# A change to a kernel

A Trainium2 kernel in raw Bass. Each change is traced through the code before it is run; then its result is given, and at the end why.

## The inputs

The reference program's inputs, by name, type and shape:

~~~text
x: float32 [4, 256, 128]
ctx_1024: float32 [4, 256, 128]
mask_Bx1xSxS2_fk1: float32 [4, 1, 256, 256]
mask_Bx1xSxS2_bf1: bool [4, 1, 256, 256]
L0_attn_w_q: float32 [128, 16, 64]
L0_attn_w_k: float32 [128, 16, 64]
L0_attn_w_v: float32 [128, 16, 64]
L0_attn_w_o: float32 [128, 16, 64]
L0_xattn_Wq: float32 [128, 128]
L0_xattn_Wk: float32 [128, 128]
L0_xattn_Wv: float32 [128, 128]
L0_ffn_rhs: float32 [128, 128]
L1_attn_in_proj_w: float32 [512, 128]
L1_attn_conv_w: float32 [256, 1, 4]
L1_attn_conv_b: float32 [256]
L1_attn_x_proj_w: float32 [40, 256]
L1_attn_dt_proj_w: float32 [256, 8]
L1_attn_dt_proj_b: float32 [256]
L1_attn_A_log: float32 [256, 16]
L1_attn_D: float32 [256]
L1_attn_out_proj_w: float32 [128, 256]
L1_attn_conv_b_w: float32 [256, 1, 4]
L1_attn_conv_b_b: float32 [256]
L1_attn_x_proj_b_w: float32 [40, 256]
L1_attn_dt_proj_b_w: float32 [256, 8]
L1_attn_dt_proj_b_b: float32 [256]
L1_attn_A_b_log: float32 [256, 16]
L1_attn_D_b: float32 [256]
L1_xattn_wq: float32 [128, 128]
L1_xattn_bq: float32 [128]
L1_xattn_wk: float32 [128, 128]
L1_xattn_bk: float32 [128]
L1_xattn_wv: float32 [128, 128]
L1_xattn_bv: float32 [128]
L1_xattn_wo: float32 [128, 128]
L1_xattn_bo: float32 [128]
L1_ffn_ln_gamma: float32 [128]
L1_ffn_ln_beta: float32 [128]
L1_ffn_fc1_q: int32 [128, 512]
L1_ffn_fc1_scales: float32 [1, 512]
L1_ffn_fc1_bias: float32 [512]
L1_ffn_fc2_q: int32 [512, 128]
L1_ffn_fc2_scales: float32 [4, 128]
L1_ffn_fc2_bias: float32 [128]
L2_attn_Wq: float32 [128, 128]
L2_attn_Wk: float32 [128, 128]
L2_attn_Wv: float32 [128, 128]
L2_attn_Wg: float32 [128, 128]
L2_attn_Wgk1: float32 [128, 16]
L2_attn_Wgk2: float32 [16, 128]
L2_attn_bgk2: float32 [128]
L2_attn_gamma: float32 [128]
L2_attn_beta: float32 [128]
L2_attn_Wout: float32 [128, 128]
L2_xattn_Wsym: float32 [1, 64]
L2_xattn_Wq: float32 [192, 128]
L2_xattn_bq: float32 [128]
L2_xattn_Wk: float32 [192, 128]
L2_xattn_bk: float32 [128]
L2_xattn_Wv: float32 [192, 128]
L2_xattn_bv: float32 [128]
L2_xattn_Wo: float32 [128, 128]
L2_xattn_bo: float32 [128]
L2_xattn_distance_scale: float32 [1]
L2_xattn_parity_strength: float32 [1]
L2_xattn_localization_length: float32 [1]
L2_ffn_router_w: float32 [8, 128]
L2_ffn_w_gate: float32 [8, 176, 128]
L2_ffn_w_up: float32 [8, 176, 128]
L2_ffn_w_down: float32 [8, 128, 176]
L3_attn_wq: float32 [128, 128]
L3_attn_bq: float32 [128]
L3_attn_wk: float32 [128, 128]
L3_attn_bk: float32 [128]
L3_attn_wv: float32 [128, 128]
L3_attn_bv: float32 [128]
L3_attn_wo: float32 [128, 128]
L3_attn_bo: float32 [128]
L3_attn_rot_cos: float32 [512, 4]
L3_attn_rot_sin: float32 [512, 4]
L3_xattn_Wq: float32 [128, 128]
L3_xattn_Wkv: float32 [16, 128]
L3_xattn_Wc: float32 [128, 128]
L3_ffn_wqkv: float32 [2, 128, 1536]
L3_ffn_q_scale: float32 [2, 64]
L3_ffn_k_scale: float32 [2, 64]
L3_ffn_wo: float32 [2, 512, 128]
L3_ffn_ln_g: float32 [2, 128]
L3_ffn_ln_b: float32 [2, 128]
L3_ffn_w1: float32 [2, 128, 682]
L3_ffn_b1: float32 [2, 682]
L3_ffn_w2: float32 [2, 341, 128]
L3_ffn_b2: float32 [2, 128]
~~~

## The kernel

This version passes the check below. Parts that the changes do not touch are left out, as marked.

~~~python
import math
from contextlib import ExitStack
import numpy as np
import concourse.bass as bass
from concourse import mybir
F32 = mybir.dt.float32
U32 = mybir.dt.uint32
U8 = mybir.dt.uint8
I32 = mybir.dt.int32
ACT = mybir.ActivationFunctionType
ALU = mybir.AluOpType
AX = mybir.AxisListType
P = 128
B = 4
S = 256
# ... lines 16 to 19 left out
LN_EXP = "natural_log_exp_and_others"
# ... lines 21 to 37 left out
        return sum(n for g, _, _, n in self.fields.values() if g == group)
# ... lines 39 to 74 left out
class Chain:
    def __init__(self, eng, sem):
        self.eng, self.sem, self.n, self.reg, self.per = eng, sem, 0, None, 0
    def link(self, ins):
        ins.then_inc(self.sem, 1)
        self.n += 1
        if self.reg is None:
            self.eng.wait_ge(self.sem, self.n)
        else:
            self.eng.wait_ge(self.sem, self.reg * self.per + self.n)
    def enter(self, reg, per):
        self.reg, self.per, self.start = reg, per, self.n
# ... lines 87 to 90 left out
def stream(K, tag, jobs, banks=8, dve_first=None, act_first=None, act_last=None, on_pool=None, on_sync=None, needs=None, pe_last=None):
# ... lines 92 to 97 left out
    with ExitStack() as stack:
        sem = Sems(nc, stack, tag)
        product_done = sem("product_done")
        taken = {"act": sem("taken_by_act"), "dve": sem("taken_by_dve")}
        block = stack.enter_context(nc.Block())
        @block.tensor
        def _(pe):
            for j, (_, rows, products, _) in enumerate(jobs):
                if j >= banks:
                    eng, n = nth[j - banks]
                    pe.wait_ge(taken[eng], n)
                for ready, value in needs.get(j, ()) if needs else ():
                    pe.wait_ge(ready, value)
                for at, n, pairs in products:
                    for k, (lhsT, rhs) in enumerate(pairs):
                        last = nc.tensor.matmul(K.bank[j % banks][0:rows, at:at + n], lhsT, rhs,
                                                start=(k == 0), stop=(k == len(pairs) - 1))
                last.then_inc(product_done, 1)
            if pe_last:
                pe_last(pe)
        @block.scalar
        def _(act):
            if act_first:
                act_first(act)
            for j, (eng, _, _, evacuate) in enumerate(jobs):
                if eng == "act":
                    act.wait_ge(product_done, j + 1)
                    evacuate(K.bank[j % banks]).then_inc(taken["act"], 1)
            if act_last:
                act_last(act)
        if on_pool:
            @block.gpsimd
            def _(pool):
                on_pool(pool)
        if on_sync:
            @block.sync
            def _(sp):
                on_sync(sp)
        @block.vector
        def _(dve):
            K.chain = Chain(dve, sem("dve_own"))
            if dve_first:
                dve_first(dve)
            for j, (eng, _, _, evacuate) in enumerate(jobs):
                if eng == "dve":
                    dve.wait_ge(product_done, j + 1)
                    evacuate(K.bank[j % banks]).then_inc(taken["dve"], 1)
def weight_centring(K, stack, tag, groups, scratch=None):
# ... lines 146 to 148 left out
    sem = Sems(nc, stack, tag + "_centre")
    own, ready = sem("pool_own"), sem("weights_centred")
    def centre(pool, w):
        chain = Chain(pool, own)
# ... lines 153 to 160 left out
        nc.gpsimd.tensor_tensor(w, w, mean.to_broadcast([P, groups, P]), ALU.subtract).then_inc(ready, 1)
# ... lines 162 to 166 left out
def norm_of_centred(K, tag, banks, products=None, bias=None, inputs=None):
    nc, x = K.nc, K.x
    with ExitStack() as stack:
        sem = Sems(nc, stack, tag)
# ... lines 171 to 174 left out
        rooted, logged, inputs_ready = sem("rooted"), sem("logged"), sem("inputs_ready")
# ... lines 176 to 178 left out
        block = stack.enter_context(nc.Block())
        @block.tensor
        def _(pe):
            if bias is not None:
                nc.tensor.matmul(bias_bank[:, 0:1], K.w("centre"), bias, start=True, stop=True).then_inc(bias_done, 1)
# ... lines 184 to 195 left out
        def _(act):
# ... lines 197 to 206 left out
            for h in range(2):
                act.wait_ge(var_done, h + 1)
                nc.scalar.activation(inv_std[:, h], var_bank[h][:], ACT.Ln, bias=K.w("eps")).then_inc(logged, 1)
                act.wait_ge(logged, h + 1)
                nc.scalar.activation(inv_std[:, h], inv_std[:, h], ACT.Exp, scale=-0.5).then_inc(rooted, 1)
        @block.vector
        def _(dve):
            for h in range(2 if inputs else 0):
                inputs(h).then_inc(inputs_ready, 1)
            for h in range(2):
                dve.wait_ge(rooted, h + 1)
                if bias is None:
                    nc.vector.tensor_tensor(xh[h], banks[h][:], inv_std[:, h], ALU.mult)
                else:
                    nc.vector.scalar_tensor_tensor(out=xh[h], in0=banks[h][:], scalar=shift[:], in1=inv_std[:, h],
                                                   op0=ALU.add, op1=ALU.mult)
        @block.sync
        def _(sp):
            K.next_arrived(sp)
def add_and_norm(K, tag, products=None, bias=None, y=None, add=None, inputs=None, result=None):
    nc, x = K.nc, K.x
    with ExitStack() as stack:
        sem = Sems(nc, stack, tag)
# ... lines 230 to 233 left out
        rooted, logged, own = sem("rooted"), sem("logged"), sem("dve_own")
# ... lines 235 to 237 left out
        block = stack.enter_context(nc.Block())
        @block.tensor
        def _(pe):
            for h in range(2 if products else 0):
                if inputs:
                    pe.wait_ge(inputs_ready, h + 1)
                pairs = products(h)
                for k, (lhsT, rhs) in enumerate(pairs):
                    last = nc.tensor.matmul(K.bank[h][:], lhsT, rhs, start=(k == 0), stop=(k == len(pairs) - 1))
                last.then_inc(y_done, 1)
            for h in range(2):
                pe.wait_ge(summed, h + 1)
                nc.tensor.matmul(K.bank[2 + h][:], K.w("centre"), xh[h], start=True, stop=True).then_inc(centred, 1)
            for h in range(2):
                pe.wait_ge(squared, h + 1)
                nc.tensor.matmul(K.bank[4 + h][:], average, square[:, h], start=True, stop=True).then_inc(var_done, 1)
        @block.scalar
        def _(act):
            nc.scalar.preload_act_table_set(LN_EXP)
            for h in range(2):
                act.wait_ge(centred, h + 1)
                nc.scalar.activation(square[:, h], K.bank[2 + h][:], ACT.Square).then_inc(squared, 1)
            for h in range(2):
                act.wait_ge(var_done, h + 1)
                nc.scalar.activation(inv_std[:, h], K.bank[4 + h][:], ACT.Ln, bias=K.w("eps")).then_inc(logged, 1)
            for h in range(2):
                act.wait_ge(logged, h + 1)
                nc.scalar.activation(inv_std[:, h], inv_std[:, h], ACT.Exp, scale=-0.5).then_inc(rooted, 1)
# ... lines 266 to 285 left out
        def _(sp):
            K.next_arrived(sp)
            for h in range(2 if result is not None else 0):
                sp.wait_ge(normalised, h + 1)
                sp.dma_start(halves(result)[h], xh[h]).then_inc(K.result_out, 16)
            if result is not None:
                sp.wait_ge(K.result_out, 32)
def attention(K, tag, H, DH, q, k, v, outT, mask, masked_from, batches=B, centre_ahead=False):
# ... lines 294 to 296 left out
    NU, NB, NT = len(units), 4, 2
# ... lines 298 to 302 left out
    with ExitStack() as stack:
        sem = Sems(nc, stack, tag)
# ... lines 305 to 315 left out
        block = stack.enter_context(nc.Block())
# ... lines 317 to 375 left out
        def _(act):
            def exponentials(i, side):
# ... lines 378 to 380 left out
                for sc in range(2):
                    last = nc.scalar.activation(probs[:, i % NB, side, columns[sc]],
                                                scores_bank[2 * (i % 2) + side][:, columns[sc]], ACT.Exp,
                                                bias=negmax[:, i % NB, side, sc:sc + 1],
# ... lines 385 to 433 left out
        def _(pool):
            for i in range(NU):
                pool.wait_ge(recip_done, i + 1)
                for sc in range(2):
                    part = probs[:, i % NB, :, columns[sc]]
                    last = nc.gpsimd.tensor_tensor(part, part, rsum[:, i % NB, :, sc:sc + 1].to_broadcast(
                        [P, 2, keys[sc].stop]), ALU.mult)
                last.then_inc(scaled, 1)
BF16 = mybir.dt.bfloat16
H8, DH8, NG8 = 16, 8, 4
# ... lines 444 to 463 left out
def attention8(K, tag, q, k, v, out, mask=None, maskT=None, regrouped=False):
# ... lines 465 to 470 left out
    with ExitStack() as stack:
# ... lines 472 to 487 left out
        sem = Sems(nc, stack, tag)
# ... lines 489 to 500 left out
        block = stack.enter_context(nc.Block())
# ... lines 502 to 666 left out
        def _(act):
# ... lines 668 to 699 left out
            def exponential(u):
# ... lines 701 to 708 left out
                nc.scalar.activation(probs[n % 3][:, at], shifted_bank[at][:], ACT.Exp).then_inc(exp_done, 1)
# ... lines 710 to 714 left out
            def invert_sums(b):
# ... lines 716 to 718 left out
                nc.scalar.activation(inv[:], shifts_bank[:, S:2 * S], ACT.Ln).then_inc(sums_logged, 1)
                act.wait_ge(sums_logged, b + 1)
                nc.scalar.activation(inv[:], inv[:], ACT.Exp, scale=-1.0).then_inc(inverted, 1)
# ... lines 722 to 737 left out
        def _(pool):
# ... lines 739 to 751 left out
            own = 0
            for n in range(NQ):
# ... lines 754 to 762 left out
                pool.wait_ge(pool_own, own + 1)
                nc.gpsimd.tensor_tensor(rest8, peak, part[0], ALU.subtract).then_inc(pool_own, 1)
                pool.wait_ge(pool_own, own + 2)
                nc.gpsimd.tensor_tensor(part[1], rest8, zero, ALU.add).then_inc(pool_own, 1)
                pool.wait_ge(pool_own, own + 3)
                nc.gpsimd.tensor_tensor(part[2], rest8, part[1], ALU.subtract).then_inc(shifts_split, 1)
                own += 3
        @block.vector
        def _(dve):
            for b in range(B):
                for i in (2 * b, 2 * b + 1):
                    dve.wait_ge(rounded, i + 1)
                    nc.vector.tensor_tensor(left(i), piece(i), piece(i, 0), ALU.subtract).then_inc(less, 1)
                for i in (2 * b, 2 * b + 1):
                    dve.wait_ge(rounded2, i + 1)
                    nc.vector.tensor_tensor(piece(i, 2), left(i), piece(i, 1), ALU.subtract).then_inc(split, 1)
# ... lines 779 to 857 left out
        centre_wo, _ = weight_centring(K, stack, "L0_attn", NG, outT[:, :, 0:P // 2])
# ... lines 859 to 880 left out
def L0_xattn(K):
# ... lines 882 to 885 left out
    with ExitStack() as stack:
# ... lines 887 to 892 left out
        with ExitStack() as inner:
            sem = Sems(nc, inner, "L0_xattn_project")
            product_done, turned_done, v_taken = sem("product_done"), sem("turned_done"), sem("v_taken")
            own = sem("dve_own")
            block = inner.enter_context(nc.Block())
            @block.sync
            def _(sp):
                K.fetch_next(sp)
            @block.gpsimd
            def _(pool):
                centre_wv(pool, W("wv"))
            sides = [(x, "wq", "wq_swapped", "cos_q", "sin_q", q), (ctx, "wk", "wk_swapped", "cos_k", "sin_k", k)]
            @block.tensor
            def _(pe):
# ... lines 907 to 913 left out
                for c4 in range(2):
                    pe.wait_ge(own, 3 * (c4 + 1))
# ... lines 916 to 921 left out
            def _(act):
                for c4 in range(2):
                    act.wait_ge(product_done, 4 + c4 + 1)
                    nc.scalar.activation(v[:, 4 * c4:4 * c4 + 4, :], K.bank[2 * c4][:].rearrange(
                        "p (c d) -> p c d", c=4), ACT.Copy).then_inc(v_taken, 1)
            @block.vector
            def _(dve):
                chain = Chain(dve, own)
                for i, (_, _, _, cos, sin, dst) in enumerate(sides):
                    for h in range(2):
# ... lines 932 to 938 left out
                        nc.vector.tensor_tensor(halves(dst)[h].rearrange("p (b s) -> p b s", b=2), part[0], part[1],
                                                ALU.add).then_inc(own, 1)
                        chain.n += 1
                        dve.wait_ge(own, chain.n)
# ... lines 943 to 952 left out
def L0_ffn(K):
# ... lines 954 to 956 left out
    with ExitStack() as stack:
# ... lines 958 to 961 left out
        scale = sb("scale", [P, 2 * B])
# ... lines 963 to 972 left out
        with ExitStack() as inner:
            sem = Sems(nc, inner, "L0_ffn_round")
            own = sem("dve_own")
            block = inner.enter_context(nc.Block())
            @block.vector
            def _(dve):
                chain = Chain(dve, own)
                for src, sc, inv, dst in ((K.w("L0_ffn.rhsT"), wscale[:], winv[:], wints[:]),
                                          (rows[:], scale[:], inverse[:], ints[:])):
                    chain.link(nc.vector.tensor_reduce(sc, src, AX.X, ALU.max, apply_absolute_value=True))
                    chain.link(nc.vector.tensor_scalar(sc, sc, 1e-12, 1 / 127.0, ALU.max, ALU.mult))
                    chain.link(nc.vector.reciprocal(inv, sc))
                    if len(dst.shape) == 3:
                        inv = inv.unsqueeze(2)
                    chain.link(nc.vector.tensor_tensor(dst, src, inv.to_broadcast(list(dst.shape)), ALU.mult))
                    chain.link(nc.vector.tensor_scalar(dst, dst, ROUND, ROUND, ALU.add, ALU.subtract))
                    chain.link(nc.vector.tensor_scalar(dst, dst, 127.0, -127.0, ALU.min, ALU.max))
# ... lines 990 to 1003 left out
DC = 2
GUARD = 1e-12
def L1_attn(K):
# ... lines 1007 to 1011 left out
    with ExitStack() as stack:
        def sb(name, shape, scope=stack, dtype=F32):
            return scope.enter_context(nc.sbuf_tensor(f"L1_attn_{name}", shape, dtype))
        gate = sb("gate", [P, DC, T])
# ... lines 1016 to 1018 left out
        A = [sb(f"A{d}", [P, 2, DC * D_STATE]) for d in range(2)]
# ... lines 1020 to 1023 left out
        centre_out_proj, _ = weight_centring(K, stack, "L1_attn", DC)
        with ExitStack() as prep:
# ... lines 1026 to 1034 left out
            with ExitStack() as inner:
                sem = Sems(nc, inner, "L1_attn_conv")
                own, folded_ready, taps_ready = sem("dve_own"), sem("folded_ready"), sem("taps_ready")
# ... lines 1038 to 1066 left out
                def _(act):
                    for j in range(D_CONV):
                        nc.scalar.activation(turned_taps[:, j], ident, ACT.Copy, scale=W("conv_w1")[:, j:j + 1]
                                             ).then_inc(taps_ready, 1)
                    nc.scalar.activation(half_guard[:], K.w("guard"), ACT.Copy, scale=0.5)
                    for side in range(2):
                        for c in range(DC):
                            nc.scalar.activation(skip[:, side, c], ident, ACT.Copy, scale=W(f"D{side}")[:, c:c + 1])
                    def from_taps(d):
                        for h in range(2):
                            act.wait_ge(conv_done, 2 * d + h + 1)
                            nc.scalar.activation(u[d][:, first, half(h)], tap_banks[h][:], ACT.Silu,
                                                 bias=W(f"conv_b{d}")[:, first:first + 1]).then_inc(u_done, 1)
# ... lines 1080 to 1084 left out
                    for c in range(DC):
                        for h in range(2):
                            act.wait_ge(gate_done, 2 * c + h + 1)
                            nc.scalar.activation(gate[:, c, half(h)], gate_banks[2 * c + h][:], ACT.Silu)
# ... lines 1089 to 1092 left out
                def _(dve):
                    chain = Chain(dve, own)
# ... lines 1095 to 1118 left out
                def _(pool):
                    chain = Chain(pool, sem("pool_own"))
                    chain.link(nc.gpsimd.memset(ones[:], 1.0))
                    for part in (rows[0], rows[1], mirrored):
                        chain.link(nc.gpsimd.memset(part[96:, :], 0.0))
                    centre_out_proj(pool, W("out_proj"))
                @block.sync
                def _(sp):
                    K.fetch_next(sp)
# ... lines 1128 to 1131 left out
            parts = Sems(nc, prep, "L1_attn_parts")
            parted = [parts(f"parted{d}") for d in range(2)]
            def part_rows(pool, d):
                chain = Chain(pool, parted[d])
# ... lines 1136 to 1138 left out
                chain.link(nc.gpsimd.tensor_tensor(left[d][:], bc, part[0], ALU.subtract))
                chain.link(nc.gpsimd.tensor_copy(middle[d][:], left[d][:]))
                chain.link(nc.gpsimd.tensor_copy(part[1], middle[d][:]))
                chain.link(nc.gpsimd.tensor_tensor(part[2], left[d][:], middle[d][:], ALU.subtract))
            stream(K, "L1_attn_dtproj", [
# ... lines 1144 to 1147 left out
                act_last=lambda act: nc.scalar.preload_act_table_set(LN_EXP), on_pool=lambda pool: part_rows(pool, 0))
            soft = [spare, xin]
            with ExitStack() as inner:
                sem = Sems(nc, inner, "L1_attn_dt")
                own, act_own, soft_done, dt_ready = sem("dve_own"), sem("act_own"), sem("soft_done"), sem("dt_ready")
                A_exp = sem("A_exp")
                block = inner.enter_context(nc.Block())
                @block.scalar
                def _(act):
                    chain = Chain(act, act_own)
                    nc.scalar.preload_act_table_set(LN_EXP)
                    for d in range(2):
                        nc.scalar.activation(A[d][:, 0], W(f"A_log{d}"), ACT.Exp).then_inc(A_exp, 1)
                    for d in range(2):
                        for c in range(DC):
                            chain.link(nc.scalar.activation(soft[d][:, c], dt[d][:, c], ACT.Abs))
                            chain.link(nc.scalar.activation(soft[d][:, c], soft[d][:, c], ACT.Exp, scale=-1.0))
                            nc.scalar.activation(soft[d][:, c], soft[d][:, c], ACT.Ln, bias=1.0).then_inc(soft_done, 1)
                @block.vector
                def _(dve):
                    chain = Chain(dve, own)
# ... lines 1169 to 1172 left out
                    for d in range(2):
                        edge = S - 1 if d == 0 else 0
                        for c in range(DC):
                            dve.wait_ge(soft_done, d * DC + c + 1)
# ... lines 1177 to 1189 left out
                def _(pool):
                    part_rows(pool, 1)
                    nc.gpsimd.tensor_copy(batches(mirrored[0:96, :]), batches(rows[1][0:96, :])[:, :, ::-1])
                    for c in range(DC):
                        pool.wait_ge(dt_ready, DC + c + 1)
                        nc.gpsimd.tensor_tensor(udt[1][:, c], u[1][:, c], dt[1][:, c], ALU.mult)
                @block.tensor
                def _(pe):
                    for c in range(DC):
                        for h in range(2):
                            for side in range(2):
                                nc.tensor.matmul(K.bank[4 + 2 * c + h][:], skip[:, side, c],
                                                 u[side][:, c, h * HALF:(h + 1) * HALF],
                                                 start=(side == 0), stop=False, skip_group_check=True)
        with ExitStack() as loops:
# ... lines 1205 to 1207 left out
            with ExitStack() as inner:
                sem = Sems(nc, inner, "L1_attn_gate")
                cleared, closed = sem("cleared"), sem("closed")
                block = inner.enter_context(nc.Block())
                @block.tensor
                def _(pe):
                    centre_tokens(K, K.bank[0:2])
                    pe.wait_ge(cleared, 1)
                    for j in range(4):
                        last = nc.tensor.matmul(K.bank[4 + j][:], ident, z[:, 0, 0], start=False, stop=True,
                                                skip_group_check=True)
                    last.then_inc(closed, 1)
                @block.vector
                def _(dve):
                    nc.vector.memset(z[:, 0, 0], 0.0).then_inc(cleared, 1)
                    dve.wait_ge(closed, 1)
                    for c in range(DC):
                        for h in range(2):
                            g = gate[:, c, h * HALF:(h + 1) * HALF]
                            nc.vector.tensor_tensor(g, K.bank[4 + 2 * c + h][:], g, ALU.mult)
        norm_of_centred(K, "L1_attn_norm", K.bank[0:2], lambda h: [(0, HALF, [
            (W("out_proj")[:, c * P:(c + 1) * P], gate[:, c, h * HALF:(h + 1) * HALF]) for c in range(DC)])])
def scan_states(K, A, dt, after_dt, udt, rows, mirrored, select, half_guard, r, w, state, z, copied):
# ... lines 1231 to 1238 left out
    with ExitStack() as stack:
        sem = Sems(nc, stack, "L1_attn_scan")
# ... lines 1241 to 1244 left out
        block = stack.enter_context(nc.Block())
# ... lines 1246 to 1280 left out
        def _(act):
            def decay(g, c):
# ... lines 1283 to 1286 left out
                if g % (2 * D_STATE) == 0:
                    edge = two(a_bank[c][:])[:, :, (S - 1) * d:(S - 1) * d + 1]
                    nc.scalar.activation(edge, two(ident[:, 0:2]), ACT.Copy, scale=0.0)
                nc.scalar.activation(two(a_bank[c][:])[:, :, lo:lo + S - 1],
                                     two(dt[d][:, c, tokens(half)])[:, :, lo:lo + S - 1], ACT.Exp,
                                     scale=A[d][:, 0, at:at + 1]).then_inc(a_done, 1)
            def tanh(g):
# ... lines 1294 to 1296 left out
                for c in range(DC):
                    at = c * D_STATE + n
                    last = nc.scalar.activation(r[:, g % NS, c], after_dt[d][:, c, tokens(half)], ACT.Tanh,
                                                bias=half_guard[:], scale=A[d][:, 1, at:at + 1])
                last.then_inc(tanh_done, 1)
            def ratio(g):
                act.wait_ge(tanh_done, g + 1)
                nc.scalar.activation(r[:, g % NS], r[:, g % NS], ACT.Copy, scale=0.5, bias=0.5).then_inc(r_done, 1)
# ... lines 1305 to 1318 left out
        def _(dve):
            def enter(g):
                d, half, n = steps[g]
                dve.wait_ge(B_done, g + 1)
                if g >= 2:
                    dve.wait_ge(state_done, DC * (g - 1))
                nc.vector.tensor_tensor(w[:, g % 2], B_bank[:].unsqueeze(1).to_broadcast([P, DC, HALF]),
                                        udt[d][:, :, tokens(half)], ALU.mult).then_inc(w_done, 1)
# ... lines 1327 to 1331 left out
            enter(0)
            for g, (d, half, n) in enumerate(steps):
                step = -1 if d else 1
                if g + 1 < G:
                    enter(g + 1)
# ... lines 1337 to 1348 left out
        def _(pool):
            for g in range(G):
                pool.wait_ge(r_done, g + 1)
                pool.wait_ge(state_done, DC * (g + 1))
                if g >= NS:
                    pool.wait_ge(summed, g - NS + 1)
                nc.gpsimd.tensor_tensor(z[:, g % NS], state[:, g % NS], r[:, g % NS], ALU.mult).then_inc(z_done, 1)
                if g % 2 == 1:
                    pool.wait_ge(z_done, g + 1)
                    pool.wait_ge(C_copied, g // 2 + 1)
                    nc.gpsimd.tensor_tensor(z[:, g % NS], z[:, g % NS],
                                            copied[:, g // 2 % 2].unsqueeze(1).to_broadcast([P, DC, HALF]), ALU.mult
                                            ).then_inc(pool_weighted, 1)
def head_jobs(K, pairs, bias, dst, scale, eng="dve"):
    jobs = []
    for g in range(dst.shape[1]):
        for h in range(2):
            out = dst[:, g, h * HALF:(h + 1) * HALF]
            if eng == "dve":
                jobs.append(affine_job(K, P, HALF, pairs(g, h), out, 0.0 if bias is None else bias[:, g:g + 1], scale))
            else:
                assert scale == 1.0
                jobs.append(("act", P, [(0, HALF, pairs(g, h))], lambda bank, out=out, g=g: K.nc.scalar.activation(
                    out, bank[:], ACT.Identity, bias=0.0 if bias is None else bias[:, g:g + 1])))
# ... lines 1373 to 1380 left out
def L1_xattn(K):
# ... lines 1382 to 1384 left out
    with ExitStack() as stack:
# ... lines 1386 to 1390 left out
        sem = Sems(nc, stack, "L1_xattn_mask")
# ... lines 1392 to 1397 left out
        centre_wo, _ = weight_centring(K, stack, "L1_xattn", 1)
# ... lines 1399 to 1404 left out
        def scale_maskT(act):
            act.wait_ge(mask_in, 32)
            nc.scalar.activation(maskT[:], maskT[:], ACT.Copy, scale=-1e9)
        group = lambda w, src: lambda g, h: [(W(w)[:, g * P:(g + 1) * P], halves(src)[h])]
        stream(K, "L1_xattn_qkv",
               interleave(head_jobs(K, group("wk", ctx), W("bk"), k, 1.0, "act"),
                          head_jobs(K, group("wq", x), W("bq"), q, 1 / math.sqrt(DH8)))
# ... lines 1412 to 1415 left out
def norm_core(K, tag, src, dst, scale=None, shift=None, dve_first=None, on_sync=None, pe_last=None):
    nc = K.nc
    with ExitStack() as stack:
        sem = Sems(nc, stack, tag)
# ... lines 1420 to 1422 left out
        var_done, rooted, own, logged = sem("var_done"), sem("rooted"), sem("dve_own"), sem("logged")
        average = K.w("average")
        block = stack.enter_context(nc.Block())
        @block.tensor
        def _(pe):
            for h in range(2):
                nc.tensor.matmul(K.bank[2 + h][:], K.w("centre"), halves(src)[h], start=True, stop=True
                                 ).then_inc(centred, 1)
            for h in range(2):
                pe.wait_ge(squared, h + 1)
                nc.tensor.matmul(K.bank[4 + h][:], average, square[:, h], start=True, stop=True).then_inc(var_done, 1)
            if pe_last:
                pe_last(pe)
        @block.scalar
        def _(act):
            nc.scalar.preload_act_table_set(LN_EXP)
            for h in range(2):
                act.wait_ge(centred, h + 1)
                nc.scalar.activation(square[:, h], K.bank[2 + h][:], ACT.Square).then_inc(squared, 1)
            for h in range(2):
                act.wait_ge(var_done, h + 1)
                nc.scalar.activation(inv_std[:, h], K.bank[4 + h][:], ACT.Ln, bias=K.w("eps")).then_inc(logged, 1)
            for h in range(2):
                act.wait_ge(logged, h + 1)
                nc.scalar.activation(inv_std[:, h], inv_std[:, h], ACT.Exp, scale=-0.5).then_inc(rooted, 1)
        if on_sync:
            @block.sync
            def _(sp):
                on_sync(sp)
        @block.vector
        def _(dve):
            chain = Chain(dve, own)
            if dve_first:
                dve_first(dve)
            for h in range(2):
                d = halves(dst)[h]
                dve.wait_ge(rooted, h + 1)
                chain.link(nc.vector.tensor_tensor(d, K.bank[2 + h][:], inv_std[:, h], ALU.mult))
                if scale is not None:
                    nc.vector.tensor_scalar(d, d, scale, shift, ALU.mult, ALU.add)
def L1_ffn(K):
# ... lines 1464 to 1468 left out
    with ExitStack() as stack:
# ... lines 1470 to 1473 left out
        def widen(dve):
            nc.vector.tensor_scalar(w1[:], W("fc1_q").bitcast(I32), 128.0, None, ALU.subtract)
            nc.vector.scalar_tensor_tensor(out=w2[:], in0=W("fc2_q").bitcast(I32), scalar=128.0, in1=W("fc2_scales"),
                                           op0=ALU.subtract, op1=ALU.mult)
        norm_core(K, "L1_ffn_pre", x, n, W("ln_gamma"), W("ln_beta"), dve_first=widen, on_sync=K.fetch_next)
        jobs = []
        for m in range(NF):
            for h in range(2):
                jobs.append(("act", P, [(0, HALF, [(w1[:, m * P:(m + 1) * P], halves(n)[h])])],
                             lambda bank, m=m, h=h: nc.scalar.activation(
                                 y[:, m, h * HALF:(h + 1) * HALF], bank[:], ACT.Silu,
                                 bias=W("fc1_bias")[:, m:m + 1], scale=W("fc1_scales")[:, m:m + 1])))
# ... lines 1486 to 1490 left out
                                                  for m in range(NF)], add=add)
def L2_attn(K):
    nc, x = K.nc, K.x
    K.use_weights("L2_attn")
    W = lambda n: K.w("L2_attn." + n)
    RANK = 16
    with ExitStack() as stack:
        def sb(name, shape):
            return stack.enter_context(nc.sbuf_tensor(f"L2_attn_{name}", shape, F32))
        v, gate, outgate, low = sb("v", [P, T]), sb("gate", [P, T]), sb("outgate", [P, T]), sb("low", [RANK, T])
        o = sb("o", [P, T])
        centre_wout, _ = weight_centring(K, stack, "L2_attn", 1)
        kv, state = sb("kv", [P, 2, T]), sb("state", [P, 2, T])
        stream(K, "L2_attn_project", [
            copy_job(K, "act", RANK, HALF, [(W("wgk1"), halves(x)[h])], halves(low)[h]) for h in range(2)] + [
            copy_job(K, "dve", P, HALF, [(W("wv"), halves(x)[h])], halves(v)[h]) for h in range(2)] + [
            ("act", P, [(0, HALF, [(W("wg"), halves(x)[h])])],
             lambda bank, h=h: nc.scalar.activation(halves(outgate)[h], bank[:], ACT.Silu)) for h in range(2)],
            on_sync=K.fetch_next, on_pool=lambda pool: centre_wout(pool, W("wout")))
# ... lines 1510 to 1536 stand in the diff
            block = inner.enter_context(nc.Block())
            @block.tensor
            def _(pe):
                for i in range(DH8):
                    for name, bank, done, read in (("wk_spread", 0, keys_done, kv_done),
                                                   ("wq_spread", 4, queries_done, weighted)):
                        if i >= 2:
                            pe.wait_ge(read, i - 1)
                        for h in range(2):
# ... lines 1546 to 1559 stand in the diff
                    nc.vector.tensor_tensor_scan(state[:, i % 2], gate[:], kv[:, i % 2], 0.0, ALU.mult, ALU.add
                                                 ).then_inc(state_done, 1)
                    dve.wait_ge(state_done, i + 1)
                    dve.wait_ge(queries_done, i + 1)
                    for h in range(2):
                        sh = halves(state[:, i % 2])[h]
                        last = nc.vector.tensor_tensor(sh, sh, K.bank[4 + 2 * (i % 2) + h][:], ALU.mult)
                    last.then_inc(weighted, 1)
            @block.gpsimd
            def _(pool):
                for i in range(DH8):
                    pool.wait_ge(weighted, i + 1)
                    if i == 0:
                        nc.gpsimd.tensor_copy(o[:], state[:, 0]).then_inc(added, 1)
                    else:
                        pool.wait_ge(added, i)
                        nc.gpsimd.tensor_tensor(o[:], o[:], state[:, i % 2], ALU.add).then_inc(added, 1)
        norm_core(K, "L2_attn_inner", o, o, W("gamma"), W("beta"), pe_last=lambda pe: centre_tokens(K, K.bank[0:2]))
        norm_of_centred(K, "L2_attn_norm", K.bank[0:2], lambda h: [(0, HALF, [(W("wout"), halves(o)[h])])],
                     inputs=lambda h: nc.vector.tensor_tensor(halves(o)[h], halves(o)[h], halves(outgate)[h], ALU.mult))
def L2_xattn(K):
    nc, x, ctx = K.nc, K.x, K.ctx
    W = lambda n: K.w("L2_xattn." + n)
    with ExitStack() as stack:
# ... lines 1584 to 1589 left out
        bias, near = sb("bias", [P, 2, S]), sb("near", [P, 1])
        sym = sb("sym", [P, 2 * S])
        sem = Sems(nc, stack, "L2_xattn_mask")
        mask_in, near_done, own, sym_done = sem("mask_in"), sem("near_done"), sem("dve_own"), sem("sym_done")
# ... lines 1594 to 1598 left out
        centre_wo, _ = weight_centring(K, stack, "L2_xattn", 1)
        def distance_slope(act):
            nc.scalar.activation(near[:], W("localization_length"), ACT.Exp, scale=-1.0).then_inc(near_done, 1)
        def make_masks(dve):
            nc.vector.tensor_scalar(sym[:], W("odd"), W("wsym"), None, ALU.mult).then_inc(sym_done, 1)
            chain = Chain(dve, own)
            bf = bias[:].rearrange("p c s -> p (c s)")
# ... lines 1606 to 1611 left out
            chain.link(nc.vector.tensor_scalar(bf, bf, 1 / math.sqrt(DH8), None, ALU.mult))
            dve.wait_ge(mask_in, 32)
            for m, kept in ((maskT, keepT), (mask, keep)):
                chain.link(nc.vector.tensor_scalar(m[:], kept[:], 1.0, -MASKED, ALU.subtract, ALU.mult))
                for b in range(B):
                    mb = m[:, 2 * b:2 * b + 2, :]
                    nc.vector.tensor_tensor(mb, mb, bias[:], ALU.add)
# ... lines 1619 to 1621 left out
        stream(K, "L2_xattn_qkv",
               interleave(head_jobs(K, group("wk", ctx), W("bk"), k, 1.0, "act"),
                          head_jobs(K, group("wq", x), W("bq"), q, 1 / math.sqrt(DH8)))
# ... lines 1625 to 1630 left out
def L2_ffn(K):
# ... lines 1632 to 1636 left out
    with ExitStack() as stack:
# ... lines 1638 to 1650 left out
        with ExitStack() as inner:
            sem = Sems(nc, inner, "L2_ffn_experts")
            router_done, own, shifted, exp_done, cleared = (sem(n) for n in ("router_done", "dve_own", "shifted", "exp_done",
# ... lines 1654 to 1660 left out
            block = inner.enter_context(nc.Block())
            @block.sync
            def _(sp):
                K.fetch_next(sp)
# ... lines 1665 to 1712 left out
            def _(act):
                act.wait_ge(shifted, 1)
                nc.scalar.activation(probs[:], probs[:], ACT.Exp).then_inc(exp_done, 1)
                for j in range(EARLY):
                    act.wait_ge(up_done, j + 1)
                    nc.scalar.activation(ahead[:, j, 0], K.bank[3 * (j % 2)][:], ACT.Silu).then_inc(taken_ahead, 1)
                    nc.scalar.activation(ahead[:, j, 1], K.bank[3 * (j % 2) + 1][:], ACT.Copy).then_inc(taken_ahead, 1)
                for j in range(EARLY, len(items)):
                    act.wait_ge(up_done, j + 1)
                    if j >= EARLY + 2:
                        act.wait_ge(hidden_done, j - 1)
                    nc.scalar.activation(silu[:, j % 2], K.bank[3 * (j % 2)][:], ACT.Silu).then_inc(silu_done, 1)
            @block.vector
            def _(dve):
                chain = Chain(dve, own)
# ... lines 1728 to 1731 left out
                nc.vector.tensor_tensor(probs[:], probs[:], wide(stat[:].unsqueeze(2)), ALU.subtract).then_inc(shifted, 1)
# ... lines 1733 to 1756 left out
                chain.link(nc.vector.tensor_tensor(rest[:], combine[:], part[0], ALU.subtract))
                chain.link(nc.vector.tensor_copy(part[1], rest[:]))
                nc.vector.tensor_tensor(part[2], rest[:], part[1], ALU.subtract).then_inc(parts_ready, 1)
# ... lines 1760 to 1776 left out
            def _(pool):
                nc.gpsimd.memset(parts[:], 0.0).then_inc(cleared, 1)
                nc.gpsimd.tensor_copy(spread[:], W("spread")).then_inc(spread_ready, 1)
                centre_w_down(pool, W("w_down"))
                for j in range(EARLY):
                    pool.wait_ge(taken_ahead, 2 * (j + 1))
                    nc.gpsimd.tensor_tensor(ahead[:, j, 0], ahead[:, j, 0], ahead[:, j, 1], ALU.mult).then_inc(product_ahead, 1)
        norm_of_centred(K, "L2_ffn_norm", K.bank[6:8])
def regroup(K, q, k, v, on_pool):
# ... lines 1786 to 1789 left out
    scale = 1 / math.sqrt(DH8)
    with ExitStack() as stack:
# ... lines 1792 to 1800 left out
        bias = {"q": turned_b["q"][:], "k": turned_b["k"][:], "v": W("bv")}
        sem = Sems(nc, stack, "L3_attn_regroup")
        own, turned = sem("dve_own"), sem("weights_turned")
# ... lines 1804 to 1806 left out
        block = stack.enter_context(nc.Block())
        @block.sync
        def _(sp):
            K.fetch_next(sp)
        @block.gpsimd
        def _(pool):
            on_pool(pool)
# ... lines 1814 to 1854 left out
        def _(act):
            def pack(n, fq):
                act.wait_ge(product_done, 4 * order.index(n) + (fq | 1) + 1)
                nc.scalar.activation(pack_target(n, fq), pack_source(n, fq), ACT.Identity,
                                     bias=bias[n][:, fq:fq + 1]).then_inc(packed_act, 1)
# ... lines 1860 to 1870 left out
        def _(dve):
            chain = Chain(dve, own)
            by_16 = lambda ap: ap.unsqueeze(1).to_broadcast([P, 16, DH8])
            nc.vector.tensor_tensor(sin_col[:], W("sin_col"), W("sign_col"), ALU.mult)
            chain.link(nc.vector.tensor_tensor(sin_row[:], W("sin_row"), W("sign_row"), ALU.mult))
            for n in "kq":
# ... lines 1877 to 1882 left out
                if n == "q":
                    chain.link(last)
                    last = nc.vector.tensor_scalar(b[:], b[:], scale, None, ALU.mult)
                    chain.link(nc.vector.tensor_tensor(w[:], w[:], spare[:], ALU.add))
                    nc.vector.tensor_scalar(w[:], w[:], scale, None, ALU.mult).then_inc(turned, 1)
# ... lines 1888 to 1891 left out
            for n in "kq":
                for fq in (2, 3):
                    dve.wait_ge(product_done, 4 * order.index(n) + (fq | 1) + 1)
                    nc.vector.tensor_scalar(pack_target(n, fq), pack_source(n, fq), bias[n][:, fq:fq + 1], None,
# ... lines 1896 to 1901 left out
def L3_attn(K):
# ... lines 1903 to 1905 left out
    with ExitStack() as stack:
# ... lines 1907 to 1910 left out
        centre_wo, _ = weight_centring(K, stack, "L3_attn", 1)
# ... lines 1912 to 1914 left out
def L3_xattn(K):
# ... lines 1916 to 1919 left out
    KV = P + DH8
    with ExitStack() as stack:
# ... lines 1922 to 1925 left out
        centre_wc, _ = weight_centring(K, stack, "L3_xattn", 1)
        with ExitStack() as prep:
# ... lines 1928 to 1932 left out
            sem = Sems(nc, prep, "L3_xattn_memory")
            probe_done, q_done, scores_done, kv_done = (sem(n) for n in ("probe_done", "q_done", "scores_done", "kv_done"))
            probe_taken, q_taken, kv_taken = (sem(n) for n in ("probe_taken", "q_taken", "kv_taken"))
            own, picked, turned, turn_taken = (sem(n) for n in ("dve_own", "picked", "turned", "turn_taken"))
# ... lines 1937 to 1940 left out
            block = prep.enter_context(nc.Block())
            @block.sync
            def _(sp):
                K.fetch_next(sp)
            @block.gpsimd
            def _(pool):
                centre_wc(pool, W("wc"))
            @block.tensor
            def _(pe):
# ... lines 1950 to 1981 left out
                def values(h):
                    for c in range(4 * h, 4 * h + 4):
                        for mc in range(2):
                            last = nc.tensor.matmul(values_bank[:, c * DH8:(c + 1) * DH8],
# ... lines 1986 to 2071 left out
        def _(dve):
            nc.vector.tensor_copy(dst[0:hp], K.x[0:hp])
        @block.gpsimd
        def _(pool):
            nc.gpsimd.memset(db[hp:, :, 0:1], 0.0)
            nc.gpsimd.tensor_copy(db[hp:, :, 1:], xb[hp:, :, 0:S - 1])
        if on_act:
            @block.scalar
            def _(act):
                on_act(act)
        if on_sync:
            @block.sync
            def _(sp):
                on_sync(sp)
def add_to_x(K, tag, products, bias=None, on_sync=None):
# ... lines 2087 to 2093 left out
def L3_ffn(K, layer):
# ... lines 2095 to 2098 left out
    HM = 3
    K.use_weights(tag)
    W = lambda n: K.w(f"{tag}.{n}")
    with ExitStack() as stack:
# ... lines 2103 to 2110 left out
        with ExitStack() as attn:
            q, k = sb("q", [P, NG, T], attn), sb("k", [P, NG, T], attn)
            v = sb("v", [P, 2 * B, H * DH], attn)
            with ExitStack() as inner:
                sem = Sems(nc, inner, tag + "_qk")
                product_done, squared, norm_done, rooted = (sem(n) for n in ("product_done", "squared", "norm_done",
                                                                             "rooted"))
                own, turned, summed, finished = sem("dve_own"), sem("turned"), sem("summed"), sem("finished")
                bounded, logged = sem("bounded"), sem("logged")
# ... lines 2120 to 2150 left out
                def _(act):
                    nc.scalar.preload_act_table_set(LN_EXP)
                    def invert(pair):
                        for j in pair:
                            act.wait_ge(bounded, j + 1)
                            nc.scalar.activation(norm[:, j % 4], norm[:, j % 4], ACT.Ln).then_inc(logged, 1)
                        for j in pair:
                            act.wait_ge(logged, j + 1)
                            nc.scalar.activation(norm[:, j % 4], norm[:, j % 4], ACT.Exp, scale=-0.5).then_inc(rooted, 1)
# ... lines 2160 to 2207 left out
                def _(pool):
                    for j in range(len(items)):
                        pool.wait_ge(turned, j + 1)
                        nc.gpsimd.tensor_tensor(part[:, j % 4, 0], part[:, j % 4, 0], part[:, j % 4, 1], ALU.add
                                                ).then_inc(summed, 1)
# ... lines 2213 to 2218 left out
        with ExitStack() as ff:
# ... lines 2220 to 2222 left out
            stream(K, tag + "_gates", [
                ("act", P, [(0, HALF, [(w1(HM + m), halves(shifted)[h])])],
                 lambda bank, m=m, h=h: nc.scalar.activation(gelu[:, m, at(h)], bank[:], ACT.Gelu,
                                                             bias=W("b1")[:, HM + m:HM + m + 1]))
# ... lines 2227 to 2249 left out
def constants():
# ... lines 2251 to 2268 left out
    scale = base[None, :] ** ((t - S // 2) / f(32.0))[:, None]
# ... lines 2270 to 2275 left out
def retention_constants():
# ... lines 2277 to 2280 left out
    scale = base[None, :] ** (pos[:, None] / f(512.0))
# ... lines 2282 to 2378 left out
        ).astype(np.float32) for f4 in range(4)], 1)
# ... lines 2380 to 2442 left out
~~~

## The check

Each version is built for the chip and then run in the instruction-level simulator with its race detector on. The run must end, and the outputs must be finite and agree with the reference within bounds. A version can fail by a data race, a semaphore race, a deadlock, NaN or inf, wrong values, a read of memory that it has not written, or a refusal by the build. The simulator fills memory that was never written with NaN and refuses most reads of bytes that still belong to an earlier tile. The race detector takes semaphore waits and drains, with what follows from them, as order. Queue order serves between TensorE's matmuls and transposes, except in the row-tile case below; on another engine it does not order a compute instruction's write after an earlier compute instruction's read, whatever the distance. It also counts as data races, when nothing orders them, two engines on one PSUM bank and 32-partition quadrant, reads included; two matmuls from different row tiles of one tiling mode into one bank and quadrant; and two Pool instructions in which different Q7 cores both read or both write the same 16 partitions, the cores being counted from each operand's start partition. A wait on an engine's compute instruction covers its earlier compute instructions. Most reads of SBUF or PSUM bytes last written under another tensor's name are refused, padding included.

## Change 1, to the kernel above

~~~diff
--- before.py
+++ after.py
@@ -1510,27 +1510,8 @@
         stream(K, "L2_attn_gate", [affine_job(K, P, HALF, [(W("wgk2")[0:RANK], halves(low)[h])], halves(gate)[h],
                                               W("bgk2"), 1.0) for h in range(2)])
         with ExitStack() as inner:
-            sem = Sems(nc, inner, "L2_attn_decay")
-            own, act_own, soft_done, logged, decayed = (sem(n) for n in ("dve_own", "act_own", "soft_done", "logged",
-                                                                         "decayed"))
-            block = inner.enter_context(nc.Block())
-            @block.scalar
-            def _(act):
-                chain = Chain(act, act_own)
-                chain.link(nc.scalar.activation(o[:], gate[:], ACT.Abs))
-                chain.link(nc.scalar.activation(o[:], o[:], ACT.Exp, scale=-1.0))
-                nc.scalar.activation(o[:], o[:], ACT.Ln, bias=1.0).then_inc(soft_done, 1)
-                act.wait_ge(logged, 1)
-                nc.scalar.activation(gate[:], gate[:], ACT.Exp, scale=1 / 16.0).then_inc(decayed, 1)
-            @block.vector
-            def _(dve):
-                dve.wait_ge(soft_done, 1)
-                nc.vector.scalar_tensor_tensor(out=gate[:], in0=gate[:], scalar=0.0, in1=o[:], op0=ALU.min,
-                                               op1=ALU.subtract).then_inc(logged, 1)
-                dve.wait_ge(decayed, 1)
-                nc.vector.memset(gate[:].rearrange("p (b s) -> p b s", b=B)[:, :, 0:1], 0.0)
-        with ExitStack() as inner:
             sem = Sems(nc, inner, "L2_attn_scan")
+            act_own, soft_done, logged, decayed, cut = (sem(n) for n in ("act_own", "soft_done", "logged", "decayed", "cut"))
             keys_done, queries_done, kv_done, state_done = (sem(n) for n in ("keys_done", "queries_done", "kv_done",
                                                                              "state_done"))
             weighted, added = sem("weighted"), sem("added")
@@ -1546,14 +1527,34 @@
                             last = nc.tensor.matmul(K.bank[bank + 2 * (i % 2) + h][:], W(name)[:, i * P:(i + 1) * P],
                                                     halves(x)[h], start=True, stop=True)
                         last.then_inc(done, 1)
+            @block.scalar
+            def _(act):
+                chain = Chain(act, act_own)
+                nc.scalar.preload_act_table_set(LN_EXP)
+                chain.link(nc.scalar.activation(o[:], gate[:], ACT.Abs))
+                chain.link(nc.scalar.activation(o[:], o[:], ACT.Exp, scale=-1.0))
+                nc.scalar.activation(o[:], o[:], ACT.Ln, bias=1.0).then_inc(soft_done, 1)
+                act.wait_ge(logged, 1)
+                nc.scalar.activation(gate[:], gate[:], ACT.Exp, scale=1 / 16.0).then_inc(decayed, 1)
             @block.vector
             def _(dve):
-                for i in range(DH8):
+                def enter(i):
                     dve.wait_ge(keys_done, i + 1)
                     for h in range(2):
                         last = nc.vector.tensor_tensor(halves(kv[:, i % 2])[h], K.bank[2 * (i % 2) + h][:], halves(v)[h],
                                                        ALU.mult)
                     last.then_inc(kv_done, 1)
+                enter(0)
+                dve.wait_ge(soft_done, 1)
+                nc.vector.scalar_tensor_tensor(out=gate[:], in0=gate[:], scalar=0.0, in1=o[:], op0=ALU.min,
+                                               op1=ALU.subtract).then_inc(logged, 1)
+                enter(1)
+                dve.wait_ge(decayed, 1)
+                nc.vector.memset(gate[:].rearrange("p (b s) -> p b s", b=B)[:, :, 0:1], 0.0).then_inc(cut, 1)
+                dve.wait_ge(cut, 1)
+                for i in range(DH8):
+                    if i >= 2:
+                        enter(i)
                     dve.wait_ge(kv_done, i + 1)
                     if i >= 2:
                         dve.wait_ge(added, i - 1)
~~~

### Trace

1. Diff hunks in order.
 - Hunk 1 removes the `L2_attn_decay` block, its semaphores (`own`, `act_own`, `soft_done`, `logged`, `decayed`) and the barrier at its end. `act_own, soft_done, logged, decayed, cut` now live in `L2_attn_scan`.
 - Hunk 2 adds a scalar body with a table preload that runs Abs, Exp, Ln on `o` and Exp on `gate`.
 - Hunk 2 also turns the kv product into `enter(i)` (banks 0 to 3, `kv` slots 0 and 1). It runs `enter(0)`, log-sigmoid on `gate`, `enter(1)`, memset, `cut`, then the loop with `enter(i)` only for i >= 2.

2. Names. Does any surviving line use `own`, which is gone? The vector body shown builds no `Chain`, and its waits use `keys_done`, `kv_done`, `state_done`, `queries_done`, `added`, `soft_done`, `decayed`, `cut`. The pool body uses `weighted` and `added`. The scalar body uses `act_own`, `soft_done`, `logged`, `decayed`. Every one is created in the new tuple or the kept lines. `LN_EXP` is a module constant already passed to `preload_act_table_set` in `add_and_norm`. No SBUF tensor is added.

3. First use of `gate` and `o` by ScalarE. `gate` is filled by the `L2_attn_gate` stream, whose Block closes before this one opens; the removed decay block read it across that same boundary. Abs writes all of `o[:]` before anything reads it. `chain.link` gives Abs `act_own` = 1 with a wait for 1, Exp 2 with a wait for 2, and then Ln runs in place and raises `soft_done`. ScalarE is a strict FIFO, but order between these dependent accesses comes from the waits, and each is present.

4. Table set. Are Abs, Exp and Ln all served after the preload? The Trainium skill states on the ScalarE page that `natural_log_exp_and_others` holds both exp and ln and that cheap functions such as abs are in every set. The L1 softplus block runs the same three after the same preload. `bias=1.0` with Ln and immediate scales also occur there.

5. `gate` hand-offs. The DVE waits `soft_done` >= 1, then `scalar_tensor_tensor` reads `gate` and `o` and overwrites `gate`. ScalarE's Abs read of `gate` is earlier than Ln, which the wait covers. `logged` = 1 releases ScalarE's in-place Exp on `gate`, and `decayed` = 1 releases the memset of column 0 of each batch. `enter(1)` sits between and touches only `kv`, `v` and banks 2 and 3. The memset raises `cut` and `dve.wait_ge(cut, 1)` stands before the first scan, so the scan's read of `gate` follows the same-engine memset by a semaphore. This wait replaces the Block end that used to order it.

6. `kv` slots. Trip i=0: `enter(0)` wrote `kv[:, 0]` from banks 0 and 1, leaving `kv_done` = 1. `enter(1)` wrote `kv[:, 1]` from banks 2 and 3, leaving 2. The loop waits `kv_done` >= 1 and scans slot 0. Could the wait for 1 be met by the increment of `enter(1)` first? Both come from one engine in FIFO order, and the later one's completion covers the earlier, so value 1 means `enter(0)` has finished.
 Trip i=1: wait for 2, scan slot 1.
 Trip i=2: `enter(2)` overwrites slot 0, last read by scan 0. `dve.wait_ge(state_done, i + 1)` with i=0 already passed, which orders that write after the read.
 Trip i=7: `enter(7)` overwrites slot 1, read by scan 5; `state_done` >= 6 passed in trip 5. Then `kv_done` >= 8 is the eighth increment.

7. PSUM and progress of TensorE. Trip 0 writes banks 0, 1 and 4, 5; trip 1 writes 2, 3 and 6, 7, all without waits, so `keys_done` reaches 2 and `enter(1)` cannot starve. Trip 2 waits `kv_done` >= 1 before banks 0 and 1: satisfied by `enter(0)`, whose reads of these banks are then complete. Queries of trip 2 wait `weighted` >= 1 before banks 4 and 5, last read by the products of trip 0. `enter(2)` needs `keys_done` >= 3, whose matmuls depend only on `kv_done`.
 Trip 3 keys write banks 2 and 3 after `kv_done` >= 2, raised by `enter(1)`. They also follow the trip 2 queries, which need only `weighted` = 1, raised in trip 0. Running `enter(1)` early may release keys 3 sooner, but `enter(1)` is finished then, and the DVE's other reads are in other banks.
 Trip 7 waits `kv_done` >= 6 and `weighted` >= 6, both made by trip 5. ScalarE touches no PSUM here, so no new pair shares a bank. No cycle appears.

8. Suspicion: `o` is scratch for the decay while the Pool engine uses it as the accumulator in the same Block now. Can the Pool's `tensor_copy(o[:], state[:, 0])` race with ScalarE's Ln write or the DVE's read of `o`? The Pool waits `weighted` >= 1. That increment is on a DVE product issued after waits on `cut` and `decayed`. `decayed` follows `logged`, raised by the instruction that read `o`, which itself followed `soft_done`. So both the write and the read precede the copy through semaphores.

9. `state` slots. Scan i>=2 keeps its wait `added` >= i-1: trip 2 waits for 1, the Pool's copy of slot 0; trip 7 waits for 6, the add of slot 1 from trip 5. `weighted` trails both half products, and the scan's own in-place product follows `state_done`. For trip 2's `enter` before that wait, no `state` byte is involved. `added` is still raised once per Pool trip, with waits 1 to 7 on the Pool itself.

10. Values. min(g,0) minus ln(1+exp(-|g|)), then exp over 16 and the zeroed batch starts, are the same arithmetic in the same order. After the Block, `norm_core` takes `o` as the accumulator, unaffected by the scratch use. Semaphore need is eleven in this scope, below the 256 on the core, of which some are reserved.

11. Weighing. No unordered access, unmet wait or value change was found. The riskiest new access is the Pool's write of `o` in the Block where ScalarE and the DVE still use it; `pool.wait_ge(weighted, i + 1)` with the chain through `logged` and `decayed` closes it. The next is the scan after the memset, closed by `dve.wait_ge(cut, 1)`. The forecast is a pass.

Verdict before the run: it passes the check (chance of passing: 94 in 100).

### Result

The version passed the check.

## Why change 1 passed

A near version failed with a data race:

~~~text
RaceCondition: Single-core race (core 0)
READ(L2_attn_gate) without proper synchronization with prior op WRITE(L2_attn_gate) which is DVE instruction #888, but this READ is only synchronized with DVE instructions through #885.
Prior Instruction I-7546 : DVE Memset wait:S[L2_attn_scan_decayed]>=1 out=[dt.float32@L2_attn_gate_set:[[1024, 128], [256, 4]]] mode=Const constant=0 
[cut]
~~~

From that version to this one:

~~~diff
--- before.py
+++ after.py
@@ -1512,5 +1512,5 @@
         with ExitStack() as inner:
             sem = Sems(nc, inner, "L2_attn_scan")
-            act_own, soft_done, logged, decayed = (sem(n) for n in ("act_own", "soft_done", "logged", "decayed"))
+            act_own, soft_done, logged, decayed, cut = (sem(n) for n in ("act_own", "soft_done", "logged", "decayed", "cut"))
             keys_done, queries_done, kv_done, state_done = (sem(n) for n in ("keys_done", "queries_done", "kv_done",
                                                                              "state_done"))
@@ -1551,5 +1551,6 @@
                 enter(1)
                 dve.wait_ge(decayed, 1)
-                nc.vector.memset(gate[:].rearrange("p (b s) -> p b s", b=B)[:, :, 0:1], 0.0)
+                nc.vector.memset(gate[:].rearrange("p (b s) -> p b s", b=B)[:, :, 0:1], 0.0).then_inc(cut, 1)
+                dve.wait_ge(cut, 1)
                 for i in range(DH8):
                     if i >= 2:
~~~

The easiest place to break was the move of the `gate` preparation into the Block that scans it. The removed `L2_attn_decay` block ended before the scans began. Now the memset of `gate` and `tensor_tensor_scan(state[:, i % 2], gate[:], ...)` stand in one Block on the same engine, with no `gate` write between them. The line that keeps it right is `dve.wait_ge(cut, 1)`, fed by `.then_inc(cut, 1)` on the memset.

The near version lacks only `cut`. Its message names the prior write, a `DVE Memset` on `L2_attn_gate` as instruction #888, and a read synchronized only through #885. The reader's own line is cut off; it is likely the first scan. The only wait left directly before that scan, `kv_done` >= 1, covers `enter(0)`; the earlier `decayed` wait covers the `scalar_tensor_tensor` that raised `logged`. Neither covers the memset.

The rule comes from the message and from the Vector engine page of the Trainium skill: queue order and the DRAIN do not make a same-engine read after write safe.

The other moved hand-offs hold. `soft_done`, `logged` and `decayed` order the accesses to `gate` and `o`, and Pool's copy into `o` waits for `weighted`, which comes after them.

The trace in hindsight. The forecast was right. Step 5 decided it: it put `dve.wait_ge(cut, 1)` between the memset and the scan and saw that it replaces the Block end. The near version's race confirms that an order is needed there. The recount agrees: eleven semaphores in the scope, `state_done` >= 6 before `enter(7)`, `added` >= 6 before the scan of trip 7, `kv_done` and `weighted` >= 6 on TensorE in trip 7. Step 11 ranked Pool's write of `o` above the scan after the memset, though the near run failed at the latter. The pass settles the deadlock and value doubts of steps 7 and 10 in the simulator; no run on a chip is shown.

To carry over. When two Blocks are merged, find each same-engine write whose reader was ordered only by the Block end, as with the VectorE memset of `gate`, and check that a semaphore on that write or on a later compute instruction of its engine is waited on before the read, or that an explicit drain stands between them.
